# A change to a kernel

A Trainium2 kernel in raw Bass. Each change is traced through the code before it is run; then its result is given, and at the end why.

## The inputs

The reference program's inputs, by name, type and shape:

~~~text
L0_attn_x: float32 [1, 2048, 128]
L0_attn_ln_gamma: float32 [128]
L0_attn_ln_beta: float32 [128]
L0_attn_w_qkv: float32 [128, 384]
L0_attn_b_qkv: float32 [384]
L0_attn_w_out: float32 [128, 128]
L0_attn_b_out: float32 [128]
L0_ffn_ln1_g: float32 [128]
L0_ffn_ln1_b: float32 [128]
L0_ffn_ln2_g: float32 [128]
L0_ffn_ln2_b: float32 [128]
L0_ffn_Wq: float32 [128, 128]
L0_ffn_bq: float32 [128]
L0_ffn_Wk: float32 [128, 128]
L0_ffn_bk: float32 [128]
L0_ffn_Wv: float32 [128, 128]
L0_ffn_bv: float32 [128]
L0_ffn_Wo: float32 [128, 128]
L0_ffn_bo: float32 [128]
L0_ffn_Wr: float32 [128, 8]
L0_ffn_br: float32 [8]
L0_ffn_e_w1: float32 [8, 128, 512]
L0_ffn_e_b1: float32 [8, 512]
L0_ffn_e_w2: float32 [8, 512, 128]
L0_ffn_e_b2: float32 [8, 128]
L1_attn_W_in: float32 [128, 256]
L1_attn_conv_w: float32 [256, 1, 4]
L1_attn_conv_b: float32 [256]
L1_attn_W_x: float32 [256, 40]
L1_attn_W_dt: float32 [8, 256]
L1_attn_b_dt: float32 [256]
L1_attn_A_log: float32 [256, 16]
L1_attn_D: float32 [256]
L1_attn_W_out: float32 [256, 128]
L1_ffn_weight: float32 [128, 128]
L1_ffn_alpha: float32 [1]
L1_ffn_bias: float32 [128]
L2_attn_Wq: float32 [128, 128]
L2_attn_bq: float32 [128]
L2_attn_Wk: float32 [128, 128]
L2_attn_bk: float32 [128]
L2_attn_Wv: float32 [128, 128]
L2_attn_bv: float32 [128]
L2_attn_Wo: float32 [128, 128]
L2_attn_bo: float32 [128]
L2_attn_orf: float32 [32, 8]
L2_ffn_rW1: float32 [64, 128]
L2_ffn_rb1: float32 [64]
L2_ffn_ln_g: float32 [64]
L2_ffn_ln_b: float32 [64]
L2_ffn_rW2: float32 [8, 64]
L2_ffn_rb2: float32 [8]
L2_ffn_qW: float32 [8, 128, 128]
L2_ffn_qb: float32 [8, 128]
L2_ffn_kW: float32 [8, 128, 128]
L2_ffn_kb: float32 [8, 128]
L2_ffn_vW: float32 [8, 128, 128]
L2_ffn_vb: float32 [8, 128]
L2_ffn_oW: float32 [8, 128, 128]
L2_ffn_ob: float32 [8, 128]
L3_attn_conv_w: float32 [4, 1, 128]
L3_attn_conv_b: float32 [128]
L3_attn_Wp: float32 [128, 128]
L3_attn_bp: float32 [128]
L3_attn_Ws: float32 [128, 64]
L3_attn_bs: float32 [64]
L3_attn_A_log: float32 [64]
L3_attn_dt_log: float32 [64]
L3_attn_Wo: float32 [64, 128]
L3_attn_bo: float32 [128]
L3_ffn_W_router: float32 [128, 4]
L3_ffn_W1: float32 [4, 128, 512]
L3_ffn_b1: float32 [4, 512]
L3_ffn_Wo: float32 [512, 128]
L3_ffn_bo: float32 [128]
L3_ffn_ln_gamma: float32 [128]
L3_ffn_ln_beta: float32 [128]
~~~

## The kernel

This version passes the check below. Parts that the changes do not touch are left out, as marked.

~~~python
import concourse.bass as bass
from concourse import mybir
from contextlib import ExitStack
import numpy as np
F32 = mybir.dt.float32
BF16 = mybir.dt.bfloat16
ALU = mybir.AluOpType
ACT = mybir.ActivationFunctionType
X = mybir.AxisListType.X
P = 128
T = 2048
NT = T // P
NC = T // 512
H = 16
HD = P // H
NPAIR = H // 2
PARTS_Q = (2, 1, 0, 0, 0, 1)
NR = len(PARTS_Q)
ROWS_OF_Q = (slice(2, 5), slice(1, 6, 4), slice(0, 1))
ROWS_OF_K = (slice(0, 3), slice(4, 6), slice(3, 4))
ROWS = NR * HD
SCALE = HD ** -0.5
MASKED = -1e30
class Chain:
    def __init__(self, eng, sem):
        self.eng, self.sem, self.n = eng, sem, 0
    def __call__(self, ins):
        self.n += 1
        ins.then_inc(self.sem, 1)
        self.eng.wait_ge(self.sem, self.n)
# ... lines 31 to 49 left out
    def sem(self, name):
        s = self.nc.alloc_semaphore(name=f"{self.layer}{name}")
        self.sems.append(s)
        return s
# ... lines 54 to 61 left out
def head_order(v):
    return v.rearrange("c (p j d) -> c j d p", p=NPAIR, j=2)
def split_heads(v):
    return v.rearrange("c (j d p) -> c j d p", p=NPAIR, j=2)
def pair_order(v):
    return v.rearrange("c (p j d) -> c j p d", p=NPAIR, j=2)
def split_pairs(v):
    return v.rearrange("c (j p d) -> c j p d", p=NPAIR, j=2)
def pair_column(v):
    return v.rearrange("(p j d a) -> j p d a", p=NPAIR, j=2, a=1)
# ... lines 72 to 125 left out
                                        pattern=[[-1, P]], channel_multiplier=1).then_inc(zeroed, 1)
            pool.wait_ge(zeroed, 4)
class Attention:
    def __init__(self, c, ctx):
        sb, nc = c.sb, c.nc
        self.hi = sb(ctx, "part_hi", [P, T], BF16)
        self.mid = sb(ctx, "part_mid", [P, T], BF16)
        self.lo = sb(ctx, "part_lo", [P, T], BF16)
        self.kx = sb(ctx, "k_parts", [P, 2, NPAIR, T], BF16)
        self.v = sb(ctx, "v_and_ones", [P, 2, NT, H, HD + 1], F32)
        self.q = sb(ctx, "q_parts", [P, 3, NPAIR, P], BF16)
        self.prob = c.qk[:, :, :].rearrange("p a (b j k q) -> p (a b) j k q", b=2, j=2, k=2)
        self.mx = sb(ctx, "chunk_max", [P, H, NC], F32)
        self.negm = sb(ctx, "minus_max", [P, H], F32)
        self.rest = sb(ctx, "minus_max_rest", [P, 4, 4], F32)
        self.mparts = sb(ctx, "minus_max_parts", [P, 4, 2, 3, 2], BF16)
        self.mrow = sb(ctx, "minus_max_rows", [12, 4, P], BF16)
        self.oTs = sb(ctx, "out_channels", [P, 512], F32)
        self.out = sb(ctx, "out_and_denominators", [P, H, HD + 1], F32)
        self.rden = sb(ctx, "denominators", [P, H], F32)
        self.start = sb(ctx, "start_credit", [P, 7], F32)
        self.one = sb(ctx, "one", [P, 1], F32)
        self.ones = sb(ctx, "ones_rows", [3, T], BF16)
        self.wp = sb(ctx, "w_head_order", [P, 2, P], F32)
        self.q_dram = nc.dram_tensor(f"{c.layer}q_rows_dram", [2, NPAIR, HD, NR, T], BF16, kind="Internal").ap()
        self.k_rows_dram = nc.dram_tensor(f"{c.layer}k_rows_dram", [2, NPAIR, HD, NR, T], BF16, kind="Internal").ap()
        self.k_dram = nc.dram_tensor(f"{c.layer}k_parts_dram", [8, 2, NPAIR, HD, NR, T], BF16, kind="Internal").ap()
class AttentionConstants:
    FILLS = 3
    def __init__(self, c, at, buffers):
        self.c, self.at, self.buffers = c, at, buffers
        self.filled, self.ones_set = c.sem("attn_filled"), c.sem("attn_ones_set")
    def gpsimd(self):
        g, at = self.c.nc.gpsimd, self.at
        g.memset(at.ones[:, :], 1.0).then_inc(self.filled, 1)
        g.memset(at.v[:, :, :, :, :], 1.0).then_inc(self.filled, 1)
        g.memset(at.one[:, :], 1.0).then_inc(self.filled, 1)
    def wait(self, eng):
        eng.wait_ge(self.filled, self.FILLS)
    def sync(self, sp):
        self.wait(sp)
        at = self.at
        ones = at.ones[:, :].unsqueeze(1).to_broadcast([3, NPAIR, T])
        for k in range(self.buffers):
            for j in range(2):
                sp.dma_start(at.kx[64 * j + ROWS:64 * j + ROWS + 3, k, :, :], ones).then_inc(self.ones_set, 16)
    def sync_end(self, sp):
        sp.wait_ge(self.ones_set, 16 * 2 * self.buffers)
def store_rows(eng, dram, part, rows, stored):
    n = len(range(NR)[rows])
    for j in range(2):
# ... lines 177 to 184 stand in the diff
        n = len(range(NR)[ROWS_OF_K[which]])
        for j in range(2):
            eng.dma_start(at.k_dram[bass.ds(e, 1), j, :, :, ROWS_OF_K[which], :].rearrange("e p d n t -> (e p d) n t"),
                          part[64 * j:64 * j + 64, :].unsqueeze(1).to_broadcast([64, n, T])).then_inc(parts_stored, 16)
def load_keys(c, at, eng, buf, e, g, k_loaded):
    pairs = slice(2 * g, 2 * g + 2)
    for j in range(2):
        eng.dma_start(at.kx[64 * j:64 * j + ROWS, buf, pairs, :],
                      at.k_dram[bass.ds(e, 1), j, pairs].rearrange("e p d r t -> (e p) (d r) t").rearrange("p r t -> r p t")).then_inc(k_loaded, 16)
class Span:
    def __init__(self, causal):
        self.causal = causal
    def key_tiles(self, tile, u):
        return [kt for kt in (2 * u, 2 * u + 1) if not self.causal or kt <= tile]
    def steps(self, tile):
        return tile // 2 + 1 if self.causal else NT // 2
    def chunks(self, tile):
        return tile // 4 + 1 if self.causal else NC
    def width(self, tile, chunk):
        return P * (tile % 4 + 1) if self.causal and chunk == tile // 4 else 512
    def step_base(self, tile):
        return sum(4 * self.steps(i) for i in range(tile)) if self.causal else tile * (2 * NT)
    def max_base(self, tile):
        return sum(NPAIR * self.chunks(i) for i in range(tile)) if self.causal else tile * (NPAIR * NC)
class Ring:
    BANK0, BANKS = 4, 3
    def __init__(self, span, lead, tiles, routed):
        self.span, self.lead, self.late = span, lead, 2 if span.causal else 1
        self.tiles, self.routed = tiles, routed
        self.orders = [self.fills(i) for i in range(tiles + 1)]
        self.base = [self.BANKS if routed else 0]
        for order in self.orders:
            self.base.append(self.base[-1] + len(order))
        self.size = len(self.orders[1])
        assert not routed or self.base[1] == self.size and self.size % self.BANKS == 0
    def rows_in(self, g):
        ahead, group = divmod(g + self.lead - self.late, 4)
        return group, ahead
    def due(self, i, s):
        steps = self.span.steps(i)
        g, u = s // steps, s % steps
        names = []
        if u == min(2, steps - 1):
            group, ahead = self.rows_in(g)
            if self.routed or i + ahead < self.tiles:
                names.append(f"rows{group}")
        if i > 0 and s == min(4, 4 * steps - 2):
            names.append("out")
        if self.routed and s == 12:
            names.append("q")
        if self.routed and i > 0 and s in (14, 20):
            names.append("outT" if s == 14 else "proj")
        return names
    def fills(self, i):
        if i == self.tiles:
            return [(0, 0), (0, 1), "out", "outT", "proj"] if self.routed else ["out"]
        steps = 4 * self.span.steps(i)
        order = [(0, 0), (0, 1)]
        for s in range(steps):
            if s + 1 < steps:
                order += [(s + 1, 0), (s + 1, 1)]
            order += self.due(i, s)
        return order
    def place(self, i, name):
        return self.orders[i].index(name)
    def number(self, i, n):
        return self.base[i] + n if isinstance(i, int) else i * self.size + n
    def bank(self, i, n):
        return self.BANK0 + (self.base[i] + n if isinstance(i, int) else n) % self.BANKS
    def free_when(self, i, n):
        return self.number(i, n + 1)
    def read_when(self, i, n):
# ... lines 257 to 263 stand in the diff
    span = Span(tri is not None)
    ring = Ring(span, lead, tiles, routed is not None)
    SLOTS = 3
    oT = c.ps[:, 7, :]
    def first_pass_of(i, g):
        ahead, group = divmod(g + lead, G)
        return group, i + ahead
    def exists(tile):
        return routed is not None or tile < tiles
    def each_tile(eng, body):
        if not routed:
            for i in range(tiles):
                body(i)
            return tiles
        for i in range(2 * routed.least_rounds):
            body(i)
        rounds = eng.value_load(routed.rounds[0:1, 0:1], min_val=routed.least_rounds, max_val=tiles // 2)
        for r in range(routed.least_rounds, tiles // 2):
            with eng.If(rounds > r):
                body(2 * r)
                body(2 * r + 1)
        return rounds * 2
    def kx(tile):
        return at.kx[:, tile % 2 if routed else 0]
    def vx(tile):
        return at.v[:, tile % 2 if routed else 0]
    q_loaded = [c.sem(f"attn_q_loaded{k}") for k in range(2)]
    max_loaded = [c.sem(f"attn_max_loaded{g}") for g in range(G)]
    s1_ready, s1_read = c.sem("attn_s1_ready"), c.sem("attn_s1_read")
    s2_ready, s2_read, pv_done = c.sem("attn_s2_ready"), c.sem("attn_s2_read"), c.sem("attn_pv_done")
    negm_ready, mparts_ready = c.sem("attn_negm_ready"), c.sem("attn_mparts_ready")
    first_rows_turned, first_rows_copied = c.sem("attn_first_rows_turned"), c.sem("attn_first_rows_copied")
    oT_copied, oT_filled = c.sem("attn_oT_copied"), c.sem("attn_oT_filled")
    pool_chain, rden_ready, heads_ready = c.sem("attn_pool_chain"), c.sem("attn_rden_ready"), c.sem("attn_heads_ready")
    if routed:
        k_loaded = [[c.sem(f"attn_k_loaded{k}{g}") for g in range(G)] for k in range(2)]
        v_loaded = [c.sem(f"attn_v_loaded{k}") for k in range(2)]
        last_y_stored = c.sem("attn_last_y_stored")
        first_q_turned, first_q_copied = c.sem("attn_first_q_turned"), c.sem("attn_first_q_copied")
        qparts_ready, w_out_loaded, y_stored = c.sem("attn_qparts_ready"), c.sem("attn_w_out_loaded"), c.sem("attn_y_stored")
    QL = 16 * (2 * NR if routed else 2)
    KL = 16 * 2
    ML = 16 * 2
    VL = 16 * 2
    with nc.Block() as block:
        @block.sync
        def _(sp):
            def load_q(tile):
                slot, loaded = tile % SLOTS, q_loaded[tile % 2]
                if routed:
                    sp.wait_ge(qparts_ready, tile + 1)
                    for j in range(2):
                        for r, which in enumerate(PARTS_Q):
                            sp.dma_start(at.q[64 * j + r:64 * j + ROWS:NR, slot, :, :],
                                         routed.qparts[64 * j:64 * j + 64, which, :]).then_inc(loaded, 16)
                else:
                    for j in range(2):
                        sp.dma_start(at.q[64 * j:64 * j + ROWS, slot, :, :],
                                     at.q_dram[j].rearrange("p d r t -> (d r) p t")[:, :, tile * P:(tile + 1) * P]).then_inc(loaded, 16)
            def load_max(g, tile):
                for j in range(2):
                    sp.dma_start(at.q[64 * j + ROWS:64 * j + ROWS + 3, tile % SLOTS, 2 * g:2 * g + 2, :],
# ... lines 326 to 375 left out
            for g in range(lead - ring.late):
# ... lines 377 to 397 left out
        def _(pool):
# ... lines 399 to 404 left out
                    ins.then_inc(pool_chain, 1)
                    pool.wait_ge(pool_chain, self.k)
            def same(dst, src):
                ones = at.one[:, :] if len(src.shape) == 2 else at.one[:, :].unsqueeze(2)
                return g_.tensor_tensor(dst, src, ones.to_broadcast(list(src.shape)), ALU.mult)
            def split(src, parts, rest, link, ready):
                link(same(parts[0], src))
                link(g_.tensor_tensor(rest, src, parts[0], ALU.subtract))
                link(same(parts[1], rest))
                g_.tensor_tensor(parts[2], rest, parts[1], ALU.subtract).then_inc(ready, 1)
            link = Link()
            def split_max(g, tile):
                pool.wait_ge(negm_ready, tile * G + (g + 1))
                split(at.negm[:, 4 * g:4 * g + 4].rearrange("p (a j) -> p j a", j=2), [at.mparts[:, g, :, n, :] for n in range(3)],
                      at.rest[:, g, :].rearrange("p (j a) -> p j a", j=2), link, mparts_ready)
            def split_q():
                split(routed.qT[:, :], [routed.qparts[:, n, :] for n in range(3)], routed.qrest[:, :], link, qparts_ready)
            if routed:
                for k in range(2):
                    if k:
                        pool.wait_ge(q_loaded[0], QL)
                    pool.wait_ge(first_q_copied, k + 1)
                    split_q()
            for g in range(lead):
                split_max(g, 0)
            def whole_tile(i):
                if routed:
                    routed.load_index(pool, i + 2, i % 2)
                for g in range(G):
                    group, tile = first_pass_of(i, g)
                    if routed and g == 0:
                        pool.wait_ge(routed.list_loaded, i * 16 + 48)
                        routed.gather(pool, i % 2)
                    if routed and g == 2:
                        pool.wait_ge(q_loaded[(i + 1) % 2], ((i + 1) // 2 + 1) * QL)
                        pool.wait_ge(s2_read, ring.read_when(i, ring.place(i, "q")))
                        split_q()
                    if exists(tile):
                        split_max(group, tile)
            done = each_tile(pool, whole_tile)
            if routed:
                for k in range(2):
                    pool.wait_ge(routed.gathered[k], done * 8 + 16)
        @block.tensor
        def _(pe):
            def first_pass(g, unit, tile):
                chunks = span.chunks(tile)
                pp, chunk = unit // chunks, unit % chunks
                if unit == 0:
                    if g == 0:
# ... lines 455 to 460 stand in the diff
                diagonal = tri is not None and chunk == chunks - 1
                pe.wait_ge(s1_read, span.max_base(tile) + (n + 1))
                for j in range(2):
                    last = nc.tensor.matmul(c.ps[:, 2 * (n % 2) + j, 0:width], at.q[64 * j:64 * j + ROWS, tile % SLOTS, pair, :],
                                            kx(tile)[64 * j:64 * j + ROWS, pair, chunk * 512:chunk * 512 + width],
                                            start=True, stop=not diagonal)
                if diagonal:
                    for j in range(2):
                        last = nc.tensor.matmul(c.ps[:, 2 * (n % 2) + j, width - P:width], c.identb[:, :], tri.query[:, :], start=False, stop=True)
                last.then_inc(s1_ready, 1)
            def second_pass(s, i):
                steps = span.steps(i)
                g, u = s // steps, s % steps
                if u == 0:
                    pe.wait_ge(max_loaded[g], i * ML + ML)
                kts = span.key_tiles(i, u)
                diagonal = tri is not None and i in kts
                bank = []
                for j in range(2):
                    n = ring.place(i, (s, j))
                    pe.wait_ge(s2_read, ring.free_when(i, n))
                    bank.append(ring.bank(i, n))
                for kk, kt in enumerate(kts):
                    for pp in range(2):
                        pair = 2 * g + pp
                        opening, closing = kk == 0 and pp == 0, kt == kts[-1] and pp == 1
                        for j in range(2):
                            last = nc.tensor.matmul(c.ps[:, bank[j], (2 * kk + pp) * P:(2 * kk + pp + 1) * P],
                                                    kx(i)[64 * j:64 * j + ROWS + 3, pair, kt * P:(kt + 1) * P],
                                                    at.q[64 * j:64 * j + ROWS + 3, i % SLOTS, pair, :],
                                                    start=opening or not diagonal, stop=not diagonal)
                            if closing and not diagonal:
                                last.then_inc(s2_ready, 1)
                if diagonal:
                    kk = len(kts) - 1
                    for j in range(2):
                        nc.tensor.matmul(c.ps[:, bank[j], 2 * kk * P:(2 * kk + 2) * P], c.identb[:, :],
                                         tri.key[:, :].unsqueeze(1).to_broadcast([P, 2, P]), start=False, stop=True).then_inc(s2_ready, 1)
            def weighted_values(s, i):
                steps = span.steps(i)
                g, u = s // steps, s % steps
                kts = span.key_tiles(i, u)
                for kk, kt in enumerate(kts):
                    for pp in range(2):
                        for j in range(2):
                            m = 2 * pp + j
                            last = nc.tensor.matmul(oT[32 * m:32 * m + HD + 1, g * P:(g + 1) * P], vx(i)[:, kt, 4 * g + m, :],
                                                    at.prob[:, s % 4, j, kk, pp * P:(pp + 1) * P], start=kt == 0, stop=u == steps - 1 and kt == kts[-1])
                last.then_inc(pv_done, 1)
            def turn_rows(g, bank):
# ... lines 511 to 527 left out
            def side_work(i, g, name):
# ... lines 529 to 531 left out
                elif name == "outT":
                    turn_heads(i, n)
                elif name == "proj":
                    project(i, n, ring.place(i, "outT"))
                elif name == "q":
# ... lines 537 to 577 left out
            for g in range(lead):
                for unit in range(2 * span.chunks(0)):
                    first_pass(g, unit, 0)
                if g > 0 and g - 1 < lead - ring.late:
# ... lines 582 to 585 left out
            pe.wait_ge(first_rows_copied, lead - ring.late)
# ... lines 587 to 600 left out
        def _(act):
# ... lines 602 to 611 left out
            def empty(name, i, n):
# ... lines 613 to 617 left out
                elif name == "outT":
                    nc.scalar.activation(routed.outT[:, :], bank[:, 0:P], ACT.Copy).then_inc(s2_read, 1)
                elif name == "proj":
                    act.wait_ge(y_stored, i * 16)
                    nc.scalar.activation(routed.y[:, :], bank[:, 0:P], ACT.Copy).then_inc(s2_read, 1)
                elif name == "q":
# ... lines 624 to 641 left out
            for g in range(lead - ring.late):
# ... lines 643 to 654 left out
        def _(dve):
# ... lines 656 to 668 left out
                dve.wait_ge(s2_read, ring.read_when(i, n))
                v.reciprocal(at.rden[:, :], at.out[:, :, HD]).then_inc(rden_ready, 1)
                dve.wait_ge(rden_ready, i)
                dst = c.heads[:, 0:1, :] if routed else c.heads[:, i:i + 1, :]
                v.tensor_tensor(dst.rearrange("p a (h d) -> p (a h) d", d=HD), at.out[:, :, 0:HD],
                                at.rden[:, :].unsqueeze(2).to_broadcast([P, H, HD]), ALU.mult).then_inc(heads_ready, 1)
            def whole_tile(i):
                for g in range(G):
                    group, tile = first_pass_of(i, g)
                    units = range(2 * span.chunks(tile)) if exists(tile) else []
                    for unit in units[:4]:
                        maximum(group, unit, tile)
                    if tri is None and g == 1 and i > 0:
                        divided(i, ring.place(i, "out"))
                    for unit in units[4:]:
                        maximum(group, unit, tile)
                    if exists(tile):
                        finish_max(group, tile)
                if tri is not None and i > 0:
                    divided(i, ring.place(i, "out"))
            v.memset(oT, 1.0).then_inc(oT_filled, 1)
            v.memset(at.start[:, 0:1], 0.0).then_inc(s1_read, 2)
            v.memset(at.start[:, 1:2], 0.0).then_inc(s2_read, ring.BANKS + ring.base[0])
            v.memset(at.start[:, 2:3], 0.0).then_inc(pv_done, 4)
            v.memset(at.start[:, 3:4], 0.0).then_inc(heads_ready, 1)
            v.memset(at.start[:, 4:5], 0.0).then_inc(oT_copied, 1)
            if routed:
                v.memset(at.start[:, 5:6], 0.0).then_inc(y_stored, 16)
                v.memset(at.start[:, 6:7], 0.0).then_inc(s2_ready, ring.base[0])
            for g in range(lead):
                for unit in range(2 * span.chunks(0)):
                    maximum(g, unit, 0)
                finish_max(g, 0)
            done = each_tile(dve, whole_tile)
            divided(done, ring.place(tiles, "out"))
            if not routed:
                dve.wait_ge(heads_ready, tiles + 1)
def l0_attention(c, at, ins, fixed):
    nc = c.nc
    c.layer = "l0a_"
    with ExitStack() as ctx:
        w = c.sb(ctx, "w_qkv", [P, 3 * P], F32)
        w_out = c.sb(ctx, "w_out", [P, P], F32)
        gamma, beta = c.sb(ctx, "gamma", [P, 1], F32), c.sb(ctx, "beta", [P, 1], F32)
        bq, bk = c.sb(ctx, "b_q", [P, 1], F32), c.sb(ctx, "b_k", [P, 1], F32)
        bv, b_out = c.sb(ctx, "b_v", [P, P], F32), c.sb(ctx, "b_out", [P, P], F32)
        b_qkv = ins["L0_attn_b_qkv"]
        pairs = [(w[:, :], ins["L0_attn_w_qkv"]), (w_out[:, :], ins["L0_attn_w_out"]),
                 (gamma[:, :], column(ins["L0_attn_ln_gamma"])), (beta[:, :], column(ins["L0_attn_ln_beta"])),
                 (bv[:, :], row_view(b_qkv[2 * P:3 * P], P)), (b_out[:, :], row_view(ins["L0_attn_b_out"], P))]
# ... lines 719 to 727 stand in the diff
    w_loaded, var_ready, std_ready, chain = c.sem("w_loaded"), c.sem("var_ready"), c.sem("std_ready"), c.sem("chain")
    w_ordered = c.sem("w_ordered")
    n_ready, h_ready, hT_psum, hT_ready = c.sem("n_ready"), c.sem("h_ready"), c.sem("hT_psum"), c.sem("hT_ready")
    q_psum, k_psum, v_psum = c.sem("q_psum"), c.sem("k_psum"), c.sem("v_psum")
    v_ready = c.sem("v_ready")
    hi_ready, rest_ready, mid_ready, lo_ready = ([c.sem(f"{n}_ready{m}") for m in "kq"] for n in ("hi", "rest", "mid", "lo"))
    k_stored, q_stored, keys_placed = c.sem("k_stored"), c.sem("q_stored"), c.sem("keys_placed")
    ps = c.ps
    def free(v):
        return v.rearrange("p t d -> p (t d)").bitcast(BF16)
    parts = ((at.hi[:, :], at.mid[:, :], at.lo[:, :]),
             (free(c.a[:, 0:NT // 2, :]), free(c.a[:, NT // 2:, :]), at.q[:, 0:2, :, :].rearrange("p k a q -> p (k a q)")))
    rest = (c.kT, c.qT)
    banks = (4, 0)
    with nc.Block() as block:
        @block.sync
        def _(sp):
            for dst, src in loads:
                sp.dma_start(dst, src, allow_slow_non_contiguous=True).then_inc(w_loaded, 16)
            if fixed:
                fixed.sync(sp)
            part_ready = ([(hi_ready[m], NC) for m in range(2)], [(mid_ready[m], 1) for m in range(2)], [(lo_ready[m], 1) for m in range(2)])
            for which in range(3):
                sp.wait_ge(*part_ready[which][0])
# ... lines 752 to 761 stand in the diff
            @block.gpsimd
            def _(pool):
                fixed.gpsimd()
                fixed.wait(pool)
        @block.vector
        def _(dve):
            v = nc.vector
            link = Chain(dve, chain)
            layer_norm_vector(c, dve, link, c.x, c.n, var_ready, std_ready, 1, norms[0][0], n_ready)
            dve.wait_ge(n_ready, NC)
            layer_norm_vector(c, dve, link, c.n, c.a, var_ready, std_ready, 2, norms[1][0], h_ready)
            dve.wait_ge(w_loaded, 16 * len(loads))
            v.tensor_copy(split_pairs(at.wp[:, 1, :]), pair_order(wk)).then_inc(w_ordered, 1)
            v.tensor_copy(split_pairs(at.wp[:, 0, :]), pair_order(wq)).then_inc(w_ordered, 1)
            for m, bias in enumerate((bk, bq)):
                for b in range(NC):
                    dve.wait_ge(hi_ready[m], b + 1)
                    chunk = slice(b * 512, (b + 1) * 512)
                    v.scalar_tensor_tensor(rest[m][:, chunk], ps[:, banks[m] + b, :], bias[:, :], parts[m][0][:, chunk],
                                           ALU.add, ALU.subtract).then_inc(rest_ready[m], 1)
            for m in range(2):
                dve.wait_ge(mid_ready[m], 1)
                v.tensor_tensor(parts[m][2], rest[m], parts[m][1], ALU.subtract).then_inc(lo_ready[m], 1)
            if fixed:
                fixed.wait(dve)
            for b in range(4):
                dve.wait_ge(v_psum, b + 1)
                v.tensor_tensor(at.v[:, 0, 4 * b:4 * b + 4, :, 0:HD], ps[:, 4 + b, :].rearrange("p (t h d) -> p t h d", t=4, h=H),
                                bv[:, :].rearrange("p (h d) -> p h d", h=H).unsqueeze(1).to_broadcast([P, 4, H, HD]),
                                ALU.add).then_inc(v_ready, 1)
            dve.wait_ge(v_ready, 4)
        @block.tensor
        def _(pe):
            transpose_tokens(c, pe, c.a, 0, hT_psum, h_ready)
            pe.wait_ge(w_ordered, 2)
            pe.wait_ge(hT_ready, NC)
            project_channels(c, at.wp[:, 1, :], c.nT, 4, k_psum)
            project_channels(c, at.wp[:, 0, :], c.nT, 0, q_psum)
            pe.wait_ge(rest_ready[0], NC)
            project_tokens(c, c.nT, wv, 4, v_psum)
        @block.scalar
        def _(act):
            layer_norm_scalar(c, act, var_ready, std_ready, 1)
            layer_norm_scalar(c, act, var_ready, std_ready, 2)
            act.wait_ge(w_loaded, 16 * len(loads))
            _, gamma, beta = norms[1]
            evacuate(c, act, 0, c.nT, hT_psum, 0, hT_ready, beta[:, :], gamma[:, :])
            for m, psum, bias in ((0, k_psum, bk), (1, q_psum, bq)):
                evacuate(c, act, banks[m], parts[m][0], psum, 0, hi_ready[m], bias[:, :])
# ... lines 811 to 816 stand in the diff
    with nc.Block() as block:
        @block.tensor
        def _(pe):
            transpose_tokens(c, pe, c.a, 0, aT_psum)
            pe.wait_ge(aT_ready, NC)
            project_tokens(c, c.nT, w_out[:, :], 4, y_psum)
        @block.scalar
        def _(act):
            evacuate(c, act, 0, c.nT, aT_psum, 0, aT_ready)
        @block.vector
        def _(dve):
            link = Chain(dve, chain)
            link(nc.vector.tensor_tensor(into[:, :, :], into[:, :, :], b_out[:, :].unsqueeze(1).to_broadcast([P, NT, P]), ALU.add))
            add_banks(c, dve, link, into, 4, y_psum)
            if then_into_x:
                link(nc.vector.tensor_tensor(c.x[:, :, :], c.x[:, :, :], into[:, :, :], ALU.add))
def add_banks(c, dve, link, into, bank0, ready):
    for b in range(4):
        sl = slice(4 * b, 4 * b + 4)
        dve.wait_ge(ready, b + 1)
        link(c.nc.vector.tensor_tensor(into[:, sl, :], into[:, sl, :], c.ps[:, bank0 + b, :].rearrange("p (t d) -> p t d", t=4), ALU.add))
class DiagonalMask:
    def __init__(self, c, ctx):
        self.query = c.sb(ctx, "mask_by_query", [P, P], BF16)
        self.key = c.sb(ctx, "mask_by_key", [P, P], BF16)
        nc = c.nc
        drawn = c.sem("mask_drawn")
        with nc.Block() as block:
            @block.gpsimd
            def _(pool):
                nc.gpsimd.memset(self.query[:, :], 0.0).then_inc(drawn, 1)
                nc.gpsimd.memset(self.key[:, :], 0.0).then_inc(drawn, 1)
                pool.wait_ge(drawn, 2)
                nc.gpsimd.affine_select(out=self.query[:, :], in_=self.query[:, :], compare_op=ALU.is_ge, fill=MASKED,
                                        base=0, pattern=[[-1, P]], channel_multiplier=1).then_inc(drawn, 1)
                nc.gpsimd.affine_select(out=self.key[:, :], in_=self.key[:, :], compare_op=ALU.is_ge, fill=MASKED,
                                        base=0, pattern=[[1, P]], channel_multiplier=-1).then_inc(drawn, 1)
                pool.wait_ge(drawn, 4)
def l0_ffn(c, at, ins):
    nc = c.nc
    c.layer = "l0f_"
    E = 8
    with ExitStack() as ctx:
        w_out, b_out = c.sb(ctx, "w_out", [P, P], F32), c.sb(ctx, "b_out", [P, P], F32)
        with ExitStack() as actx:
            w = c.sb(actx, "w_qkv", [P, 3, P], F32)
            gamma, beta = c.sb(actx, "gamma", [P, 1], F32), c.sb(actx, "beta", [P, 1], F32)
            bq, bk, bv = c.sb(actx, "b_q", [P, 1], F32), c.sb(actx, "b_k", [P, 1], F32), c.sb(actx, "b_v", [P, P], F32)
            loads = [(w[:, k, :], ins[f"L0_ffn_W{m}"]) for k, m in enumerate("qkv")]
            loads += [(w_out[:, :], ins["L0_ffn_Wo"]), (gamma[:, :], column(ins["L0_ffn_ln1_g"])),
                      (beta[:, :], column(ins["L0_ffn_ln1_b"])), (bv[:, :], row_view(ins["L0_ffn_bv"], P)),
                      (b_out[:, :], row_view(ins["L0_ffn_bo"], P))]
# ... lines 869 to 876 stand in the diff
        l0_router(c, ctx, ins, E, mix, bias)
        experts(c, ctx, E, ins["L0_ffn_e_w1"], lambda e: ins["L0_ffn_e_w2"][bass.ds(e, 1)], bias, mix)
        add_to_residual(c)
def top_choice(c, v, link, logits, best, tie, order, choice, width):
    def wide(s):
        return s.unsqueeze(2).to_broadcast([P, NT, width])
    link(v.tensor_reduce(best, logits, X, ALU.max))
    link(v.tensor_tensor(choice, logits, wide(best), ALU.is_equal))
    link(v.tensor_tensor(choice, choice, order.unsqueeze(1).to_broadcast([P, NT, width]), ALU.mult))
    link(v.tensor_reduce(tie, choice, X, ALU.max))
    link(v.tensor_tensor(choice, choice, wide(tie), ALU.is_equal))
def draw_order(c, pool, order, width, drawn):
    for e in range(width):
        c.nc.gpsimd.memset(order[:, e:e + 1], float(width - e)).then_inc(drawn, 1)
def l0_router(c, ctx, ins, E, mix, bias):
    nc = c.nc
    ps = c.ps
    with ExitStack() as rctx:
        gamma, beta = c.sb(rctx, "gamma2", [P, 1], F32), c.sb(rctx, "beta2", [P, 1], F32)
        wr, br = c.sb(rctx, "w_router", [P, E], F32), c.sb(rctx, "b_router", [P, E], F32)
        b1, b2 = c.sb(rctx, "b1_rows", [E * 4, P], F32), c.sb(rctx, "b2_rows", [E, P], F32)
        lg, ch, ex = (c.sb(rctx, n, [P, NT, E], F32) for n in ("logits", "choice", "rest"))
        best, second, tie = (c.sb(rctx, n, [P, NT], F32) for n in ("best", "second", "tie"))
        order = c.sb(rctx, "order", [P, E], F32)
        mixT = c.sb(rctx, "mix_rows", [E, T], F32)
        w_loaded, var_ready, std_ready, chain = c.sem("r_w_loaded"), c.sem("r_var_ready"), c.sem("r_std_ready"), c.sem("r_chain")
        h_ready, hT_psum, hT_ready, drawn = c.sem("r_h_ready"), c.sem("r_hT_psum"), c.sem("r_hT_ready"), c.sem("r_order_drawn")
        b1_psum, b1_ready, lg_psum, shifted, exp_ready = (c.sem("r_" + n) for n in ("b1_psum", "b1_ready", "lg_psum", "shifted", "exp_ready"))
        mix_ready, mixT_psum, mixT_ready, b2_psum = (c.sem("r_" + n) for n in ("mix_ready", "mixT_psum", "mixT_ready", "b2_psum"))
        loads = [(gamma[:, :], column(ins["L0_ffn_ln2_g"])), (beta[:, :], column(ins["L0_ffn_ln2_b"])),
                 (wr[:, :], ins["L0_ffn_Wr"]), (br[:, :], row_view(ins["L0_ffn_br"], E)),
                 (b1[:, :], ins["L0_ffn_e_b1"].rearrange("e (f p) -> (e f) p", p=P)), (b2[:, :], ins["L0_ffn_e_b2"])]
        with nc.Block() as block:
            @block.sync
            def _(sp):
                for dst, src in loads:
                    sp.dma_start(dst, src).then_inc(w_loaded, 16)
            @block.gpsimd
            def _(pool):
                draw_order(c, pool, order, E, drawn)
            @block.tensor
            def _(pe):
                transpose_tokens(c, pe, c.a, 0, hT_psum, h_ready)
                pe.wait_ge(w_loaded, 16 * len(loads))
                nc.tensor.transpose(ps[:, 4, 0:E * 4], b1[:, :], c.ident[0:E * 4, 0:E * 4]).then_inc(b1_psum, 1)
                pe.wait_ge(hT_ready, NC)
                for t in range(NT):
                    last = nc.tensor.matmul(ps[:, 5, t * E:(t + 1) * E], c.nT[:, t * P:(t + 1) * P], wr[:, :], start=True, stop=True)
                last.then_inc(lg_psum, 1)
                pe.wait_ge(mix_ready, 1)
# ... lines 927 to 937 left out
            def _(act):
                layer_norm_scalar(c, act, var_ready, std_ready, 1)
                act.wait_ge(w_loaded, 16 * len(loads))
                evacuate(c, act, 0, c.nT, hT_psum, 0, hT_ready, beta[:, :], gamma[:, :])
# ... lines 942 to 1210 left out
class BroadcastRows:
# ... lines 1212 to 1219 left out
    def load(self, eng, k, n):
        for row, dst in zip((n, n + self.n_states), self.buffers[k]):
            eng.dma_start(dst, self.dram[bass.ds(row, 1), :].to_broadcast([P, T])).then_inc(self.loaded[k], 16)
# ... lines 1223 to 1321 left out
        loads = [(w[:, :], ins["L1_ffn_weight"]), (alpha[:, :], row_view(ins["L1_ffn_alpha"], 1)), (bias[:, :], row_view(ins["L1_ffn_bias"], P))]
# ... lines 1323 to 1358 left out
def l2_performer(c, ins):
# ... lines 1360 to 1364 left out
    with ExitStack() as ctx:
        b_out, woT = c.sb(ctx, "b_out", [P, P], F32), c.sb(ctx, "woT", [P, P], F32)
        with ExitStack() as fctx:
            w, wT = c.sb(fctx, "w", [P, 4, P], F32), c.sb(fctx, "wT", [P, 3, P], F32)
            bq, bk, bv = c.sb(fctx, "b_q", [P, 1], F32), c.sb(fctx, "b_k", [P, 1], F32), c.sb(fctx, "b_v", [P, P], F32)
# ... lines 1370 to 1384 left out
            loads += [(bq[:, :], column(ins["L2_attn_bq"])), (bk[:, :], column(ins["L2_attn_bk"])),
                      (bv[:, :], row_view(ins["L2_attn_bv"], P)), (b_out[:, :], row_view(ins["L2_attn_bo"], P)), (orf[:, :], ins["L2_attn_orf"])]
            with nc.Block() as block:
# ... lines 1388 to 1477 left out
                def _(act):
                    norm.scalar(act, c.nT)
                    act.wait_ge(w_loaded, 16 * len(loads))
                    evacuate(c, act, 4, c.kT, k_psum, 0, k_ready, bk[:, :])
                    evacuate(c, act, 0, c.qT, q_psum, 0, q_ready, bq[:, :])
# ... lines 1483 to 1491 left out
                def _(dve):
# ... lines 1493 to 1508 left out
                    for b in range(4):
                        dve.wait_ge(v_psum, b + 1)
                        v.tensor_tensor(v1[:, 4 * b:4 * b + 4, :, 0:HD], ps[:, 4 + b, :].rearrange("p (t h d) -> p t h d", t=4, h=H),
                                        bv[:, :].rearrange("p (h d) -> p h d", h=H).unsqueeze(1).to_broadcast([P, 4, H, HD]), ALU.add).then_inc(v_ready, 1)
# ... lines 1513 to 1577 left out
def l2_ffn(c, at, ins, fixed):
    c.layer = "l2f_"
    E, K = 8, 2
    with ExitStack() as ctx:
# ... lines 1582 to 1586 left out
        l2_router(c, ins, rt, E, K, gate, slot, row, y_row, fixed)
        l2_prepare(c, at, ins, rt, slot, row)
        attention_loop(c, at, 3, routed=rt)
        l2_collect(c, rt, gate, y_row)
def l2_router(c, ins, rt, E, K, gate, slot, row, y_row, fixed):
    nc, ps = c.nc, c.ps
    W = P // 2
    with ExitStack() as ctx:
# ... lines 1595 to 1605 left out
        before, ones = c.sb(ctx, "before", [P, P], F32), c.sb(ctx, "ones", [P, P], F32)
# ... lines 1607 to 1619 left out
        loads = [(w1[:, :], ins["L2_ffn_rW1"]), (w2[:, :], ins["L2_ffn_rW2"]), (ob[:, :], ins["L2_ffn_ob"]),
                 (b1[:, :], row_view(ins["L2_ffn_rb1"], W)), (g1[:, :], column(ins["L2_ffn_ln_g"])),
                 (g0[:, :], column(ins["L2_ffn_ln_b"])), (b2[:, :], row_view(ins["L2_ffn_rb2"], E))]
# ... lines 1623 to 1627 left out
        with nc.Block() as block:
            @block.sync
            def _(sp):
                for dst, src in loads:
                    sp.dma_start(dst, src).then_inc(w_loaded, 16)
                fixed.sync(sp)
                fixed.sync_end(sp)
            @block.gpsimd
            def _(pool):
# ... lines 1637 to 1644 left out
                fixed.gpsimd()
                fixed.wait(pool)
# ... lines 1647 to 1783 left out
def l2_prepare(c, at, ins, rt, slot, row):
    nc, ps = c.nc, c.ps
    E, K = rt.E, 2
    with ExitStack() as ctx:
        w = c.sb(ctx, "w_qkvo", [P, 2, 4, P], F32)
        bq, bv, bk = c.sb(ctx, "b_q", [P, 2, P], F32), c.sb(ctx, "b_v", [P, 2, P], F32), c.sb(ctx, "b_k", [P, 2], F32)
# ... lines 1790 to 1796 left out
        (wT_psum, wT_ready, k_psum, hi_ready, v_psum, v_ready, q_psum, q_ready, rest_ready, mid_ready, parts_ready, ordered,
         v_stored, q_stored, blanked, scattered) = (c.sem("p_" + n) for n in (
             "wT_psum", "wT_ready", "k_psum", "hi_ready", "v_psum", "v_ready", "q_psum", "q_ready", "rest_ready", "mid_ready", "parts_ready",
             "ordered", "v_stored", "q_stored", "blanked", "scattered"))
# ... lines 1801 to 1804 left out
        with nc.Block() as block:
            def done(n, e):
                return e * n + n
            def each_expert(eng, body):
                with eng.Fori(0, E // 2) as r:
# ... lines 1810 to 1812 left out
            def _(sp):
# ... lines 1814 to 1816 left out
                def load_biases(k, e):
                    def vector(name):
                        return ins[name][bass.ds(e, 1)]
                    sp.dma_start(bq[:, k, :], vector("L2_ffn_qb").to_broadcast([P, P])).then_inc(b_loaded[k], 16)
                    sp.dma_start(bv[:, k, :], vector("L2_ffn_vb").to_broadcast([P, P])).then_inc(b_loaded[k], 16)
                    for j in range(2):
                        sp.dma_start(bk[64 * j:64 * j + 64, k:k + 1], vector("L2_ffn_kb").rearrange("e (p j d) -> j p d e", p=NPAIR, j=2)[j],
                                     allow_slow_non_contiguous=True).then_inc(b_loaded[k], 16)
                def stores(e, k, r):
# ... lines 1826 to 1832 left out
                    sp.dma_start(rt.q_dram[bass.ds(e * T, T), :].rearrange("(t p) d -> p t d", p=P), c.a).then_inc(q_stored, 16)
# ... lines 1834 to 1842 left out
                for s in (v_stored, q_stored):
# ... lines 1844 to 1848 left out
            def _(pool):
# ... lines 1850 to 1866 left out
                pool.wait_ge(q_stored, done(16, E))
# ... lines 1868 to 1898 left out
            def _(act):
# ... lines 1900 to 1904 left out
                def keys(e, k, r):
                    act.wait_ge(parts_stored[k], done(96, r))
                    act.wait_ge(b_loaded[k], r * LOADS + LOADS)
                    for n in range(NC):
                        act.wait_ge(k_psum, e * 4 + (n + 1))
                        nc.scalar.activation(parts[k][0][:, n * 512:(n + 1) * 512], ps[:, n, :], ACT.Identity, bias=bk[:, k:k + 1]).then_inc(hi_ready, 1)
# ... lines 1911 to 1918 left out
            def _(dve):
                v = nc.vector
                for n, (s, credit) in enumerate(((parts_ready, 1), (q_psum, 4), (q_ready, 4), (v_ready, 2), (parts_stored[0], 96), (parts_stored[1], 96),
                                                 (v_stored, 16), (q_stored, 16), (o_stored[1], 16))):
                    v.memset(start[:, n:n + 1], 0.0).then_inc(s, credit)
                def biases(e, k, r):
                    dve.wait_ge(b_loaded[k], r * LOADS + LOADS)
                    dve.wait_ge(q_ready, done(4, e))
                    v.tensor_copy(split_heads(bq_ordered[:, :]), head_order(bq[:, k, :])).then_inc(ordered, 1)
                    dve.wait_ge(parts_ready, done(1, e))
                    for b in range(NC):
                        dve.wait_ge(hi_ready, e * 4 + (b + 1))
                        chunk = slice(b * 512, (b + 1) * 512)
                        v.scalar_tensor_tensor(rest[:, chunk], ps[:, b, :], bk[:, k:k + 1], parts[k][0][:, chunk],
                                               ALU.add, ALU.subtract).then_inc(rest_ready, 1)
                    dve.wait_ge(v_stored, done(16, e))
                    for half in range(2):
                        dve.wait_ge(v_psum, e * 2 + (half + 1))
                        v.tensor_tensor(at.v[:, 0, 8 * half:8 * half + 8, :, 0:HD], ps[:, 4:6, :].rearrange("p b (t h d) -> p (b t) h d", t=4, h=H),
                                        bv[:, k, :].rearrange("p (h d) -> p h d", h=H).unsqueeze(1).to_broadcast([P, 8, H, HD]),
                                        ALU.add).then_inc(v_ready, 1)
                    dve.wait_ge(ordered, e + 1)
                    dve.wait_ge(q_stored, done(16, e))
# ... lines 1942 to 1984 left out
        loads = [(conv_w[:, :], ins["L3_attn_conv_w"].rearrange("k a d -> d (k a)")), (conv_b[:, :], column(ins["L3_attn_conv_b"])),
                 (wp[:, :], ins["L3_attn_Wp"]), (bp[:, :], ins["L3_attn_bp"].rearrange("(k n) -> n k", n=N)), (ws[:, :], ins["L3_attn_Ws"]),
                 (bs[:, :], column(ins["L3_attn_bs"])), (log[:, 0:1], column(ins["L3_attn_A_log"])), (log[:, 1:2], column(ins["L3_attn_dt_log"])),
                 (w_out[:, :], ins["L3_attn_Wo"]), (b_out[:, :], row_view(ins["L3_attn_bo"], P))]
# ... lines 1989 to 2053 left out
def l3_ffn(c, ins, out):
# ... lines 2055 to 2060 left out
    with ExitStack() as ctx:
        gamma, beta, b_out = (c.sb(ctx, n, [P, P], F32) for n in ("gamma", "beta", "b_out"))
# ... lines 2063 to 2073 left out
        loads = [(wr[:, :], ins["L3_ffn_W_router"]), (b_out[:, :], row_view(ins["L3_ffn_bo"], P)),
                 (gamma[:, :], row_view(ins["L3_ffn_ln_gamma"], P)), (beta[:, :], row_view(ins["L3_ffn_ln_beta"], P))]
# ... lines 2076 to 2139 left out
        with nc.Block() as block:
# ... lines 2141 to 2197 left out
            def _(dve):
# ... lines 2199 to 2206 left out
                def finish(k):
# ... lines 2208 to 2218 left out
                    for t in tiles:
                        last = v.scalar_tensor_tensor(c.a[:, t, :], c.n[:, t, :], c.mean_var[:, t, 0:1], gamma[:, :], ALU.subtract, ALU.mult)
# ... lines 2221 to 2227 left out
                link(v.tensor_tensor(c.x[:, :, :], c.x[:, :, :], beta[:, :].unsqueeze(1).to_broadcast([P, NT, P]), ALU.add))
# ... lines 2229 to 2232 left out
def build(nc, ins, out):
    with ExitStack() as ctx:
        c = Core(nc, ctx)
        constants(c, ins)
        with ExitStack() as actx:
            at = Attention(c, actx)
# ... lines 2239 to 2248 left out
        with ExitStack() as actx:
            c.layer = "l2f_"
            at = Attention(c, actx)
# ... lines 2252 to 2286 left out
~~~

## The check

Each version is built for the chip and then run in the instruction-level simulator with its race detector on. The run must end, and the outputs must be finite and agree with the reference within bounds. A version can fail by a data race, a semaphore race, a deadlock, NaN or inf, wrong values, a read of memory that it has not written, or a refusal by the build. The simulator fills memory that was never written with NaN and refuses most reads of bytes that still belong to an earlier tile. The race detector takes semaphore waits and drains, with what follows from them, as order. Queue order serves between TensorE's matmuls and transposes, except in the row-tile case below; on another engine it does not order a compute instruction's write after an earlier compute instruction's read, whatever the distance. It also counts as data races, when nothing orders them, two engines on one PSUM bank and 32-partition quadrant, reads included; two matmuls from different row tiles of one tiling mode into one bank and quadrant; and two Pool instructions in which different Q7 cores both read or both write the same 16 partitions, the cores being counted from each operand's start partition. A wait on an engine's compute instruction covers its earlier compute instructions. Most reads of SBUF or PSUM bytes last written under another tensor's name are refused, padding included.

## Change 1, to the kernel above

~~~diff
--- before.py
+++ after.py
@@ -177,8 +177,9 @@
         eng.dma_start(dram[j, :, :, rows, :].rearrange("p d n t -> (p d) n t"),
                       part[64 * j:64 * j + 64, :].unsqueeze(1).to_broadcast([64, n, T])).then_inc(stored, 16)
 def place_keys(at, eng, keys_placed):
-    for j in range(2):
-        eng.dma_start(at.kx[64 * j:64 * j + ROWS, 0, :, :], at.k_rows_dram[j].rearrange("p d r t -> (d r) p t")).then_inc(keys_placed, 16)
+    for pair in range(NPAIR):
+        for j in range(2):
+            eng.dma_start(at.kx[64 * j:64 * j + ROWS, 0, pair, :], at.k_rows_dram[j, pair].rearrange("d r t -> (d r) t")).then_inc(keys_placed, 16)
 def store_keys(at, eng, e, parts, parts_ready, count, parts_stored):
     eng.wait_ge(parts_ready, count)
     for which, part in enumerate(parts):
@@ -257,7 +258,7 @@
         return self.number(i, n + 1 + self.BANKS)
 def share(n, u, steps):
     return range(u * n // steps, (u + 1) * n // steps)
-def attention_loop(c, at, lead, tri=None, routed=None):
+def attention_loop(c, at, lead, tri=None, routed=None, keys_placed=None):
     nc = c.nc
     G = 4
     tiles = routed.tiles if routed else NT
@@ -455,6 +456,8 @@
                         pe.wait_ge(q_loaded[tile % 2], (tile // 2 + 1) * QL)
                     if routed:
                         pe.wait_ge(k_loaded[tile % 2][g], (tile // 2 + 1) * KL)
+                    elif tile == 0:
+                        pe.wait_ge(keys_placed, (g + 1) * 16 * 2 * 2)
                 pair = 2 * g + pp
                 n = g * 2 * chunks + unit
                 width = span.width(tile, chunk)
@@ -719,9 +722,9 @@
         for j in range(2):
             pairs.append((bq[64 * j:64 * j + 64, :], pair_column(b_qkv[0:P])[j]))
             pairs.append((bk[64 * j:64 * j + 64, :], pair_column(b_qkv[P:2 * P])[j]))
-        attention_layer(c, at, pairs, [(1e-5, None, None), (1e-5, gamma, beta)],
-                        w[:, 0:P], w[:, P:2 * P], w[:, 2 * P:3 * P], bq, bk, bv, fixed)
-        attention_loop(c, at, 3)
+        keys_placed = attention_layer(c, at, pairs, [(1e-5, None, None), (1e-5, gamma, beta)],
+                                      w[:, 0:P], w[:, P:2 * P], w[:, 2 * P:3 * P], bq, bk, bv, fixed)
+        attention_loop(c, at, 3, keys_placed=keys_placed)
         attention_out(c, w_out, b_out, c.n, then_into_x=True)
 def attention_layer(c, at, loads, norms, wq, wk, wv, bq, bk, bv, fixed):
     nc = c.nc
@@ -752,10 +755,7 @@
                 store_rows(sp, at.k_rows_dram, parts[0][which], ROWS_OF_K[which], k_stored)
                 sp.wait_ge(*part_ready[which][1])
                 store_rows(sp, at.q_dram, parts[1][which], ROWS_OF_Q[which], q_stored)
-            sp.wait_ge(k_stored, 16 * 2 * 3)
-            place_keys(at, sp, keys_placed)
             sp.wait_ge(q_stored, 16 * 2 * 3)
-            sp.wait_ge(keys_placed, 16 * 2)
             if fixed:
                 fixed.sync_end(sp)
         if fixed:
@@ -811,6 +811,9 @@
             for m in range(2):
                 act.wait_ge(rest_ready[m], NC)
                 nc.scalar.activation(parts[m][1], rest[m], ACT.Copy).then_inc(mid_ready[m], 1)
+            act.wait_ge(k_stored, 16 * 2 * 3)
+            place_keys(at, act, keys_placed)
+    return keys_placed
 def attention_out(c, w_out, b_out, into, then_into_x):
     nc = c.nc
     aT_psum, aT_ready, y_psum, chain = c.sem("aT_psum"), c.sem("aT_ready"), c.sem("y_psum"), c.sem("out_chain")
@@ -869,8 +872,8 @@
             for j in range(2):
                 loads.append((bq[64 * j:64 * j + 64, :], pair_column(ins["L0_ffn_bq"])[j]))
                 loads.append((bk[64 * j:64 * j + 64, :], pair_column(ins["L0_ffn_bk"])[j]))
-            attention_layer(c, at, loads, [(1e-5, None, None), (1e-5, gamma, beta)], w[:, 0, :], w[:, 1, :], w[:, 2, :], bq, bk, bv, None)
-            attention_loop(c, at, 4, tri=DiagonalMask(c, actx))
+            keys_placed = attention_layer(c, at, loads, [(1e-5, None, None), (1e-5, gamma, beta)], w[:, 0, :], w[:, 1, :], w[:, 2, :], bq, bk, bv, None)
+            attention_loop(c, at, 4, tri=DiagonalMask(c, actx), keys_placed=keys_placed)
         attention_out(c, w_out, b_out, c.n, then_into_x=False)
         mix = c.sb(ctx, "expert_weights", [P, NT, E], F32)
         bias = c.sb(ctx, "b1_columns", [P, E * 4], F32)
~~~

### Trace

1. Hunks in order.
 - `place_keys`: two DMAs become sixteen, one per `pair` and `j`; `at.kx[..., 0, pair, :]`, `at.k_rows_dram[j, pair]`, semaphore `keys_placed`.
 - `attention_loop`: new argument `keys_placed`.
 - `first_pass`: for the non-routed form at `tile == 0`, `pe.wait_ge(keys_placed, (g + 1) * 16 * 2 * 2)`.
 - `l0_attention`: takes the returned semaphore and passes it on.
 - `attention_layer`, sync block: the `k_stored` wait, the `place_keys` call and the `keys_placed` wait go.
 - `attention_layer`, scalar block: waits `k_stored`, issues `place_keys` on its own queue; the function returns `keys_placed`.
 - `l0_ffn`: the same passing, with `tri`.

2. Shapes. `k_rows_dram` is [2, 8, 8, 6, 2048], so `[j, pair]` is [8, 6, 2048], and `"d r t -> (d r) t"` gives [48, 2048]. `ROWS` is 6 * 8 = 48, so the destination `kx[64j:64j+48, 0, pair, :]` is [48, 2048]. The old pattern put row (d r) of pair p at the same partition and pair, so the bytes are the same. Both sides are BF16; no cast. The last dimension is contiguous, and the scalar queue may issue a plain DMA. Operands are legal.

3. Is the DRAM source written before the scalar queue reads it? `store_rows(sp, at.k_rows_dram, ..., k_stored)` runs for `which` 0, 1, 2, two DMAs each of 16: total 96. `act.wait_ge(k_stored, 16 * 2 * 3)` needs all 96, so every part has landed. That wait sits on the issuing engine ahead of the DMAs, which is what is needed. Closed by that line.

4. Can the new scalar wait deadlock? The last key store waits `lo_ready[0]`, which VectorE raises after `dve.wait_ge(mid_ready[m], 1)`. Both `mid_ready` increments are issued by the scalar engine before its new wait. Sync's third store therefore depends only on work ahead of it. The interleaved query stores wait `hi_ready[1]`, `mid_ready[1]` and `lo_ready[1]`, also all produced from earlier scalar work. No cycle.

5. Do the waits lost with the removed block matter elsewhere? Sync drops `k_stored` at 96 (moved to scalar) and `keys_placed` at 32 (moved to TensorE). `q_stored` at 96 stays, as does `fixed.sync_end`. So at the end of the first block, up to sixteen key DMAs can still be in flight. The first key reader is `first_pass` in the next block, through `kx(tile)`. The ones rows at partitions 64j+48 to 64j+50 come from another set of DMAs, disjoint partitions, still waited for where `fixed` is given. For `l0_ffn`, `DiagonalMask` runs a Pool block in between and touches neither `kx` nor the DRAM rows.

6. Totals on `keys_placed`. Sixteen DMAs of 16 give 256. TensorE waits at tile 0, unit 0: g = 0 at 64, g = 1 at 128, g = 2 at 192, g = 3 at 256. The last value equals the total, so no wait is out of reach. With lead 3 the first three come in `for g in range(lead)`, and g = 3 comes from `first_pass_of(0, 0)` = divmod(3, 4), group 3, tile 0. With lead 4 all four come up front. Every group passes unit 0, so each is gated.

7. Does 64 mean that pairs 0 and 1 have landed? Issue order is pair 0 j 0, pair 0 j 1, pair 1 j 0, pair 1 j 1, pair 2 j 0 and so on. The scalar engine waits for nothing between them, so all sixteen can be in flight on one semaphore. Each has 48 partitions, which splits over k = 16 engines (48 divides by 16). Each engine posts +1 when its share has landed. The Trainium skill's DMA page states that completion is not FIFO per issuing engine, and that with two DMAs in flight on one semaphore a wait for the earlier one can pass on the later one's early increments. A concrete schedule: engines 0 to 14 finish five DMAs, 75 increments, while engine 15 has finished none. The count passes 64, but rows of pairs 0 and 1 assigned to engine 15 are not in `kx`.

8. Could some other line order group 0's matmul behind those DMAs? Before its first matmul TensorE waits `q_loaded`, which counts query loads from `q_dram`, issued by sync and unrelated to the scalar key loads. `s1_read` starts from a VectorE credit. Whatever a block end orders on the engines, the printed lines show explicit completion waits for DMAs (`fixed.sync_end`, `q_stored`), and the removed wait was the one for these. Nothing printed makes 64 equal to the first four DMAs.

9. Groups 1 and 2 have the same defect, at 128 and 192: the intermediate count can be met by any mixture of the remaining DMAs. Group 3 at 256 is sound, since all increments are then in. The routed layer's key loads use `k_loaded[k][g]`, one semaphore per group, and wait on the group's full `KL` of 32; the new code instead shares one semaphore across four groups.

10. Reuse in the second layer: `k_rows_dram` and `kx` of layer 0 attention are rewritten in `l0_ffn`. The first layer's g = 3 wait at 256 covers all sixteen DMAs before its loop goes on, so no late DMA can overlap the rewrite. The semaphore is made again under the new layer name by `c.sem`; how the old ones are cleared is in lines left out.

11. Second-pass reads: `second_pass` reads pairs 2g and 2g + 1 of `kx` after the first pass of the same group on the in-order TensorE stream, so it inherits whatever that group's wait guarantees.

12. Weighing. Shapes, totals, source order and absence of deadlock close. The partial waits at 64, 128 and 192 on a semaphore shared by sixteen unordered DMAs can be met by different increments. That is a fault of the wait itself, found on any schedule by a detector of semaphore order. The unordered matmul read of `kx` against a DMA write is its consequence and a possible alternative report. The forecast is a semaphore race at the first `keys_placed` wait.

Verdict before the run: it fails with a semaphore race (chance of passing: 8 in 100).

### Result

The version failed with a semaphore race.

~~~text
SemaphoreRace: PE (I-1134) waits for semaphore $127 l0a_keys_placed >= 64, which can be met by Activation (I-350) (incremented it to 16), Activation (I-351) (incremented it to 32), Activation (I-352) (incremented it to 48), Activation (I-353) (incremented it to 64) and also by Activation (I-362) (incremented it to 208), Activation (I-363) (incremented it to 224), Activation (I-364) (incremented it to 240), Activation (I-365) (incremented it to 256): on hardware the wait may pass after either.
~~~

## Trying a fix

Step 7 found this fault: Activation I-350 to I-353 are the four DMAs of pairs 0 and 1, whose total meets `>= 64`, and I-362 to I-365 are those of pairs 6 and 7. Step 9 names the same slip at 128 and 192. One semaphore per group supplies a full-count wait.

~~~diff
--- before.py
+++ after.py
@@ -180,5 +180,5 @@
     for pair in range(NPAIR):
         for j in range(2):
-            eng.dma_start(at.kx[64 * j:64 * j + ROWS, 0, pair, :], at.k_rows_dram[j, pair].rearrange("d r t -> (d r) t")).then_inc(keys_placed, 16)
+            eng.dma_start(at.kx[64 * j:64 * j + ROWS, 0, pair, :], at.k_rows_dram[j, pair].rearrange("d r t -> (d r) t")).then_inc(keys_placed[pair // 2], 16)
 def store_keys(at, eng, e, parts, parts_ready, count, parts_stored):
     eng.wait_ge(parts_ready, count)
@@ -458,5 +458,5 @@
                         pe.wait_ge(k_loaded[tile % 2][g], (tile // 2 + 1) * KL)
                     elif tile == 0:
-                        pe.wait_ge(keys_placed, (g + 1) * 16 * 2 * 2)
+                        pe.wait_ge(keys_placed[g], 16 * 2 * 2)
                 pair = 2 * g + pp
                 n = g * 2 * chunks + unit
@@ -735,5 +735,6 @@
     v_ready = c.sem("v_ready")
     hi_ready, rest_ready, mid_ready, lo_ready = ([c.sem(f"{n}_ready{m}") for m in "kq"] for n in ("hi", "rest", "mid", "lo"))
-    k_stored, q_stored, keys_placed = c.sem("k_stored"), c.sem("q_stored"), c.sem("keys_placed")
+    k_stored, q_stored = c.sem("k_stored"), c.sem("q_stored")
+    keys_placed = [c.sem(f"keys_placed{g}") for g in range(4)]
     ps = c.ps
     def free(v):
~~~

Each semaphore now gets two pairs times two halves times 16, which is 64, and TensorE waits for exactly 64 before that group's first key read. No other DMA can meet the wait. The four waits together cover all sixteen DMAs before the second layer rewrites `kx`. Each layer needs three more semaphores, likely within the 256 on the core, of which some are reserved. The left-out order of the passes and the block end remain a small risk. Chance of passing: 87 in 100.

The patched version passed the check.

The run confirms that full waits on four semaphores close the race; the patched version was not run on a chip. The patch cures the fault: `keys_placed[g]` reaches 64 only when all four DMAs of its group have landed. It keeps the scalar queue's loads and the early start by group, and costs three more semaphores in each of the two layers. The routed form already has one semaphore per buffer and group in `k_loaded`.

## Why change 1 failed

Among equal DMA increments in flight on one semaphore, one that a `>=` wait does not count is safe only when it is ordered after the wait or after the increments that the wait counts. By the Trainium skill's DMA page, issue order on the scalar queue gives neither. Before the change, `sp.wait_ge(keys_placed, 16 * 2)` took the full total of two DMAs.

A chip would be exposed too: the page reports stale data from such a shared semaphore on trn2. This kernel was not run on a chip.

The trace in hindsight. Step 7 decided it, and its schedule recounts: 15 engines times 5 DMAs is 75, above 64, with engine 15 still to write. The totals of step 6 also hold.

The result settles step 12's choice: the report is of the wait itself, at 64, and no data race on `kx` was reported first. The waits at 128 and 192 named in step 9 were not reported; the patched version replaces them with full waits on their own semaphores. Step 10 rested partly on left-out lines for the clearing of semaphores, and step 8 left open what a block end orders.

To carry over. When one full wait on several DMAs is split into partial waits so that compute can start early, check whether those DMAs share a semaphore while in flight: a count below the full total does not say which of them have landed.
